# A change to a kernel

A Trainium2 kernel in Tile for eight cores. Each change is traced through the code before it is run; then its result is given, and at the end why.

## The inputs

From the reference program:

~~~python
kernel_name = 'mk_prb_d1_jaxref_r8_0e0523'
~~~

The reference program's inputs, by name, type and shape, before any split over the cores:

~~~text
L0_attn_x: bfloat16 [32, 256, 128]
L0_attn_Wq: bfloat16 [128, 128]
L0_attn_bq: bfloat16 [128]
L0_attn_Wk: bfloat16 [128, 128]
L0_attn_bk: bfloat16 [128]
L0_attn_Wv: bfloat16 [128, 128]
L0_attn_bv: bfloat16 [128]
L0_attn_Wl: bfloat16 [128, 128]
L0_attn_bl: bfloat16 [128]
L0_attn_Wo: bfloat16 [128, 128]
L0_attn_bo: bfloat16 [128]
L0_ffn_gate_w: bfloat16 [128, 8]
L0_ffn_gate_b: bfloat16 [8]
L0_ffn_w1: bfloat16 [8, 128, 512]
L0_ffn_b1: bfloat16 [8, 512]
L0_ffn_w2: bfloat16 [8, 512, 128]
L0_ffn_b2: bfloat16 [8, 128]
L0_ffn_ln_g: bfloat16 [128]
L0_ffn_ln_b: bfloat16 [128]
~~~

## The kernel

This version passes the check below.

~~~python
import numpy as np
import concourse.bass as bass
from concourse import mybir
from concourse.libnrt import PhysicalAddress, get_dma_mask_from_physical, logical_to_physical_core_id
dt = mybir.dt
AF = mybir.ActivationFunctionType
ALU = mybir.AluOpType
AX = mybir.AxisListType
BF, F32, I32 = dt.bfloat16, dt.float32, dt.int32
SHARD = ("core_a", "core_b", "hbm")
NT = 8
NB = 4
NS = 23
CSH = 40.0
def input_shard_spec():
    return {"L0_attn_x": (SHARD, None, None)}
def bc(ap, axis, shape):
    return ap.unsqueeze(axis).to_broadcast(shape)
def kernel(tc, ins, outs):
    nc = tc.nc
    out = outs[0][:, :, :]
    g = {k.replace("L0_attn_", "").replace("L0_ffn_", ""): v[tuple(slice(None) for _ in v.shape)] for k, v in ins.items()}
    from contextlib import ExitStack
    with ExitStack() as es:
        sp = es.enter_context(tc.sbuf_pool(name="sb", bufs=1))
        rot = es.enter_context(tc.sbuf_pool(name="rot", bufs=3))
        ps_s = es.enter_context(tc.psum_pool(name="ps_s", bufs=2))
        ps_al = es.enter_context(tc.psum_pool(name="ps_al", bufs=1))
        ps_g = es.enter_context(tc.psum_pool(name="ps_g", bufs=1))
        ps_y = es.enter_context(tc.psum_pool(name="ps_y", bufs=1))
        dp = es.enter_context(tc.tile_pool(name="dp", bufs=1, space=bass.MemoryType.DRAM))
        def T(shape, dtype=F32, name=None):
            return sp.tile(shape, dtype, name=name)
        nc.scalar.preload_act_table_set("natural_log_exp_and_others")
        x_sb = T([128, NT, 128], BF, "x_sb")
        xv = g["x"].rearrange("b (p h) d -> p b h d", h=2)
        x4 = x_sb[:].rearrange("p (b h) d -> p b h d", h=2)
        wk = T([128, 128], BF, "wk"); wl = T([128, 128], BF, "wl"); wq = T([128, 128], BF, "wq")
        wv = T([128, 128], BF, "wv"); wo = T([128, 128], BF, "wo"); gw = T([128, 8], BF, "gw")
        bcol = T([128, 3], BF, "bcol")
        nc.sync.dma_start(out=x4[:, 0:1], in_=xv[:, 0:1])
        nc.sync.dma_start(out=wk[:], in_=g["Wk"])
        nc.sync.dma_start(out=wl[:], in_=g["Wl"])
        nc.sync.dma_start(out=wq[:], in_=g["Wq"])
        nc.sync.dma_start(out=bcol[:, 0:1], in_=g["bq"].unsqueeze(1))
        nc.sync.dma_start(out=wv[:], in_=g["Wv"])
        nc.sync.dma_start(out=x4[:, 1:4], in_=xv[:, 1:4])
        nc.sync.dma_start(out=gw[:], in_=g["gate_w"])
        gbb = T([128, 8], BF, "gbb")
        nc.sync.dma_start(out=gbb[:], in_=g["gate_b"].partition_broadcast(128))
        w1 = T([128, 8, 512], BF, "w1"); w1r = T([128, 8, 512], BF, "w1r"); w2 = T([128, 8, 4, 128], BF, "w2")
        nc.sync.dma_start(out=w1[:], in_=g["w1"].rearrange("e d f -> d e f"))
        nc.sync.dma_start(out=w1r[:], in_=g["w1"][:, 127, :].partition_broadcast(128))
        nc.sync.dma_start(out=bcol[:, 1:2], in_=g["bv"].unsqueeze(1))
        nc.sync.dma_start(out=bcol[:, 2:3], in_=g["bl"].unsqueeze(1))
        nc.sync.dma_start(out=wo[:], in_=g["Wo"])
        crow = T([1, 3, 128], BF, "crow")
        for i, n in enumerate(("bo", "ln_b", "ln_g")):
            nc.sync.dma_start(out=crow[:, i, :], in_=g[n].unsqueeze(0))
        b2p = T([128, 8, 128], BF, "b2p")
        nc.vector.memset(b2p[:], 0.0)
        nc.sync.dma_start(out=b2p[0:1], in_=g["b2"].unsqueeze(0))
        xs = dp.tile([NT * 128, 128], BF, name="xs")
        def load_w2():
            nc.sync.dma_start(out=w2[:], in_=g["w2"].rearrange("e (c f) d -> f e c d", f=128))
        ident_np = np.eye(128, dtype=np.float32)
        ident = T([128, 128], BF, "ident")
        iop = T([128, 128], F32, "iop")
        nc.gpsimd.iota(iop[:], [[1, 128]], base=0, channel_multiplier=-1, allow_small_or_imprecise_dtypes=True)
        nc.vector.tensor_scalar(ident[:], iop[:], 0.0, None, op0=ALU.is_equal)
        utri = T([128, 128], BF, "utri")
        nc.vector.tensor_scalar(utri[:], iop[:], 0.0, None, op0=ALU.is_gt)
        ones = T([128, 128], BF, "ones")
        nc.vector.memset(ones[:], 1.0)
        iota8 = T([128, 8], F32, "iota8")
        nc.gpsimd.iota(iota8[:], [[1, 8]], base=0, channel_multiplier=0, allow_small_or_imprecise_dtypes=True)
        pcol = T([128, 1], I32, "pcol")
        nc.gpsimd.iota(pcol[:], [[0, 1]], base=0, channel_multiplier=1)
        pc2 = T([128, 1], I32, "pc2")
        nc.vector.tensor_scalar(pc2[:], pcol[:], 3, 3, op0=ALU.logical_shift_right, op1=ALU.bitwise_and)
        pc2f = T([128, 1], F32, "pc2f")
        nc.vector.tensor_copy(pc2f[:], pc2[:])
        msk = T([128, 4], F32, "msk"); mskb = T([128, 4], BF, "mskb")
        nc.vector.tensor_scalar(msk[:], iota8[:, 0:4], pc2f[:], None, op0=ALU.is_equal)
        nc.vector.tensor_scalar(mskb[:], iota8[:, 0:4], pc2f[:], None, op0=ALU.is_equal)
        pcolf = T([128, 1], F32, "pcolf")
        nc.vector.tensor_copy(pcolf[:], pcol[:])
        st = T([128, NT, 6], F32, "st"); mv = T([128, NT, 2], F32, "mv")
        lnv = T([128, NT], F32, "lnv"); rstd = T([128, NT], F32, "rstd")
        epsc = T([128, 1], F32, "epsc")
        nc.vector.memset(epsc[:], 1e-5)
        xn = T([128, NT, 128], BF, "xn")
        xnT = T([128, NT * 128], BF, "xnT")
        xT = T([128, NT * 128], BF, "xT")
        def stats(t0, t1):
            for t in range(t0, t1):
                nc.vector.bn_stats(st[:, t, :], x_sb[:, t, :])
            for t in range(t0, t1):
                nc.vector.bn_aggr(mv[:, t, :], st[:, t, :])
        def ln_rstd(t0, t1):
            nc.scalar.activation(lnv[:, t0:t1], mv[:, t0:t1, 1], AF.Ln, bias=epsc[:])
            nc.scalar.activation(rstd[:, t0:t1], lnv[:, t0:t1], AF.Exp, scale=-0.5)
        def ln_x(eng, t0, t1):
            for t in range(t0, t1):
                eng.tensor_scalar(xn[:, t, :], x_sb[:, t, :], mv[:, t, 0:1], rstd[:, t:t + 1],
                                  op0=ALU.subtract, op1=ALU.mult)
        def ln_t(t0, t1):
            p = ps_y.tile([128, t1 - t0, 128], BF, name="ptr", tag="y0")
            for t in range(t0, t1):
                nc.tensor.transpose(p[:, t - t0, :], xn[:, t, :], ident[:])
            nc.vector.tensor_copy(xnT[:, t0 * 128:t1 * 128], p[:].rearrange("p a b -> p (a b)"))
        wT = T([128, 2, 128], BF, "wT")
        wkl = T([128, 2, 128], BF, "wkl")
        bqc = T([128, 1], F32, "bqc")
        bvb = T([128, 128], BF, "bvb")
        def wprep():
            p = ps_g.tile([128, 2, 128], BF, name="pw", tag="g")
            nc.tensor.transpose(p[:, 0, :], wk[:], ident[:])
            nc.scalar.copy(wT[:, 0, :], p[:, 0, :])
            nc.vector.tensor_copy(bqc[:], bcol[:, 0:1])
            p2 = ps_al.tile([128, 256], F32, name="pw2", tag="al")
            nc.tensor.matmul(p2[:, 0:128], lhsT=wT[:, 0, :], rhs=wl[:], start=True, stop=True)
            nc.scalar.copy(wkl[:, 0, :], p2[:, 0:128])
        def wprep_v():
            p = ps_g.tile([128, 2, 128], BF, name="pwv", tag="g")
            nc.tensor.transpose(p[:, 1, :], wv[:], ident[:])
            nc.scalar.copy(wT[:, 1, :], p[:, 1, :])
            p2 = ps_al.tile([128, 256], F32, name="pwv2", tag="al")
            nc.tensor.matmul(p2[:, 128:256], lhsT=wT[:, 1, :], rhs=wl[:], start=True, stop=True)
            nc.scalar.copy(wkl[:, 1, :], p2[:, 128:256])
        qT = T([128, NT * 128], BF, "qT")
        kT = T([128, NT * 128], BF, "kT")
        kz = T([128, 4, NT * 128], BF, "kz")
        vx = T([128, NT, 16, 9], BF, "vx")
        nc.gpsimd.memset(vx[:, :, :, 8:9], 1.0)
        def proj_qk(b):
            s, e = b * 256, b * 256 + 256
            p = ps_y.tile([128, 512], F32, name="pk", tag="y1")
            p2 = p
            if b == 0:
                p2 = ps_y.tile([128, 512], F32, name="pq", tag="y0")
            nc.tensor.matmul(p[:, 0:256], lhsT=wkl[:, 0, :], rhs=xnT[:, s:e], start=True, stop=True)
            nc.tensor.matmul(p2[:, 256:512], lhsT=wq[:], rhs=xnT[:, s:e], start=True, stop=True)
            if b == 0:
                nc.scalar.activation(qT[:, s:e], p2[:, 256:512], AF.Identity, bias=bqc[:])
                nc.vector.tensor_scalar(kz[:, 0, s:e], p[:, 0:256], msk[:, 0:1], None, op0=ALU.mult)
                nc.scalar.copy(kT[:, s:e], p[:, 0:256])
                for i in range(1, 4):
                    nc.vector.tensor_scalar(kz[:, i, s:e], kT[:, s:e], msk[:, i:i + 1], None, op0=ALU.mult)
            else:
                nc.vector.tensor_copy(kT[:, s:e], p[:, 0:256])
                nc.vector.tensor_scalar(qT[:, s:e], p[:, 256:512], bqc[:], None, op0=ALU.add)
                for i in range(4):
                    nc.vector.tensor_scalar(kz[:, i, s:e], kT[:, s:e], msk[:, i:i + 1], None, op0=ALU.mult)
        def proj_v(b):
            pv = ps_y.tile([128, 512], F32, name="pv", tag="y1")
            for h in range(2):
                t = 2 * b + h
                nc.tensor.matmul(pv[:, h * 128:h * 128 + 128], lhsT=xnT[:, t * 128:t * 128 + 128],
                                 rhs=wkl[:, 1, :], start=True, stop=True)
            nc.vector.tensor_copy(vx[:, 2 * b:2 * b + 2, :, 0:8].rearrange("p t h d -> p (t h) d"),
                                  pv[:, 0:256].rearrange("p (a d) -> p a d", d=8))
        attnT = T([128, NB, 256], BF, "attnT")
        scale = 1.0 / np.sqrt(8.0)
        cshc = T([128, 1], F32, "cshc")
        nc.vector.memset(cshc[:], -CSH)
        def qk(b, u):
            jp, i = u // 4, u % 4
            s_ps = ps_s.tile([128, 2, 512], F32, name="s_ps", tag="s")
            for kb in range(2):
                for jj in range(2):
                    j = 2 * jp + jj
                    nc.tensor.matmul(s_ps[:, jj, kb * 256:kb * 256 + 256],
                                     lhsT=kz[32 * j:32 * j + 32, i, b * 256 + kb * 128:b * 256 + kb * 128 + 128],
                                     rhs=qT[32 * j:32 * j + 32, b * 256:b * 256 + 256], start=True, stop=True)
            P = rot.tile([128, 2, 512], BF, name="P", tag="P")
            nc.scalar.activation(P[:].rearrange("p a b -> p (a b)"), s_ps[:].rearrange("p a b -> p (a b)"),
                                 AF.Exp, scale=scale, bias=cshc[:])
            return P
        def av(b, u, P, o_ps):
            jp, i = u // 4, u % 4
            for jj in range(2):
                h = 4 * (2 * jp + jj) + i
                for qh in range(2):
                    for kb in range(2):
                        nc.tensor.matmul(o_ps[:, qh, h, :], lhsT=P[:, jj, kb * 256 + qh * 128:kb * 256 + qh * 128 + 128],
                                         rhs=vx[:, 2 * b + kb, h, :], start=(kb == 0), stop=(kb == 1))
        o_sb = T([128, NB, 2, 128], BF, "o_sb")
        def norm(b, o_ps):
            r = rot.tile([128, 2, 16], F32, name="rcp", tag="rcp")
            nc.vector.reciprocal(r[:], o_ps[:, :, :, 8])
            nc.vector.tensor_tensor(o_sb[:, b].rearrange("p t (h d) -> p (t h) d", d=8),
                                    o_ps[:, :, :, 0:8].rearrange("p t h d -> p (t h) d"),
                                    bc(r[:].rearrange("p t h -> p (t h)"), 2, [128, 32, 8]), op=ALU.mult)
        def norm_t(b):
            pt = ps_g.tile([128, 2, 128], BF, name="pot", tag="g")
            for h in range(2):
                nc.tensor.transpose(pt[:, h, :], o_sb[:, b, h, :], ident[:])
            nc.vector.tensor_copy(attnT[:, b, :], pt[:].rearrange("p a b -> p (a b)"))
        class Attn:
            def __init__(self, b, u):
                self.b, self.u = b, u
            def produce(self):
                self.P = qk(self.b, self.u)
            def consume(self):
                if self.u == 0:
                    als[self.b] = ps_al.tile([128, 2, 16, 9], F32, name="al", tag="al")
                av(self.b, self.u, self.P, als[self.b])
                if self.u == 7:
                    norm(self.b, als[self.b])
        als = {}
        iotaC = T([128, 8], F32, "iotaC")
        nc.gpsimd.iota(iotaC[:], [[128, 8]], base=0, channel_multiplier=0, allow_small_or_imprecise_dtypes=True)
        L8 = T([128, 8, 8], F32, "L8")
        nc.vector.tensor_tensor(L8[:], bc(iota8[:], 2, [128, 8, 8]), bc(iota8[:], 1, [128, 8, 8]), op=ALU.is_ge)
        iot23 = T([1, NS], F32, "iot23")
        nc.gpsimd.iota(iot23[:], [[1, NS]], base=0, channel_multiplier=0, allow_small_or_imprecise_dtypes=True)
        stok = T([128, NS], F32, "stok"); sprob = T([128, NS], F32, "sprob"); stok_i = T([128, NS], I32, "stok_i")
        xsl = T([128, NS, 128], BF, "xsl")
        iof = T([128, 128], F32, "iof")
        nc.gpsimd.iota(iof[:], [[1, 128]], base=0, channel_multiplier=0, allow_small_or_imprecise_dtypes=True)
        iob = T([128, 128], BF, "iob")
        nc.vector.tensor_copy(iob[:], iof[:])
        t128 = T([128, 16], F32, "t128")
        nc.gpsimd.iota(t128[:], [[0, 2], [128, NT]], base=0, channel_multiplier=0, allow_small_or_imprecise_dtypes=True)
        eid_i = T([1, NS], I32, "eid_i")
        prob = T([128, 2, NT], F32, "prob")
        S3 = [128, NT, 8]
        S4 = [128, 2, NT, 8]
        S8 = [128, 8, 8]
        R = {}
        def xt_t():
            p = ps_y.tile([128, NT, 128], BF, name="ptr2", tag="y0")
            for t in range(NT):
                nc.tensor.transpose(p[:, t, :], x_sb[:, t, :], ident[:])
            nc.vector.tensor_copy(xT[:], p[:].rearrange("p a b -> p (a b)"))
        def route_gate():
            pg = R["pg"] = ps_y.tile([128, 512], F32, name="pg", tag="y1")
            for t in range(NT):
                nc.tensor.matmul(pg[:, t * 8:t * 8 + 8], lhsT=xT[:, t * 128:t * 128 + 128], rhs=gw[:], start=True, stop=True)
            nc.tensor.matmul(pg[:, 64:72], lhsT=ones[:], rhs=gw[:], start=True, stop=True)
        cs = T([128, 8], F32, "cs"); lg = T(S3, F32, "lg"); lg2 = T(S3, F32, "lg2"); lg3 = T(S3, F32, "lg3"); lg4 = T(S3, F32, "lg4")
        mx = T(S3, F32, "mx"); mi = T(S3, dt.uint32, "mi"); mif = T([128, 2, NT], F32, "mif")
        oh = T(S4, F32, "oh"); cum = T(S3, BF, "cum"); dv = T([128, NT], F32, "dv"); ex = T([128, NT], F32, "ex")
        ex1 = T([128, NT], F32, "ex1")
        def route_top():
            pg = R["pg"]
            nc.vector.tensor_copy(cs[:], pg[:, 64:72])
            nc.vector.tensor_tensor(lg[:], bc(mv[:, :, 0], 2, S3), bc(cs[:], 1, S3), op=ALU.mult)
            nc.vector.tensor_tensor(lg2[:], pg[:, 0:64].rearrange("p (t e) -> p t e", e=8), lg[:], op=ALU.subtract)
            nc.vector.tensor_tensor(lg3[:], lg2[:], bc(rstd[:], 2, S3), op=ALU.mult)
            nc.vector.tensor_tensor(lg4[:], lg3[:], bc(gbb[:], 1, S3), op=ALU.add)
            for t in range(NT):
                nc.vector.max(mx[:, t, :], lg4[:, t, :])
            for t in range(NT):
                nc.vector.max_index(mi[:, t, :], mx[:, t, :], lg4[:, t, :])
            nc.vector.tensor_tensor(dv[:], mx[:, :, 1], mx[:, :, 0], op=ALU.subtract)
            nc.vector.tensor_copy(mif[:], mi[:].rearrange("p t k -> p k t")[:, 0:2, :])
            nc.scalar.activation(ex[:], dv[:], AF.Exp, scale=1.0 / 0.9)
            nc.vector.tensor_tensor(oh[:].rearrange("p k t e -> p (k t) e"),
                                    bc(mif[:].rearrange("p k t -> p (k t)"), 2, [128, 16, 8]),
                                    bc(iota8[:], 1, [128, 16, 8]), op=ALU.is_equal)
            nc.vector.tensor_tensor(cum[:], oh[:, 0], oh[:, 1], op=ALU.add)
        def route_count():
            c2 = cum[:].rearrange("p t e -> p (t e)")
            pn = R["pn"] = ps_g.tile([128, 512], F32, name="pn", tag="g")
            for t in range(NT):
                nc.tensor.matmul(pn[:, 0:8], lhsT=ones[:], rhs=cum[:, t, :], start=(t == 0), stop=(t == NT - 1))
            pp = R["pp"] = ps_y.tile([128, 512], F32, name="pp", tag="y1")
            nc.tensor.matmul(pp[:, 0:64], lhsT=utri[:], rhs=c2, start=True, stop=False)
            for t in range(1, NT):
                nc.tensor.matmul(pp[:, 8 * t:64], lhsT=ones[:], rhs=c2[:, 0:64 - 8 * t], start=False, stop=(t == NT - 1))
        nn = T([128, 8], F32, "nn"); ccm = T(S8, F32, "ccm"); ct = T([128, 8], F32, "ct"); cl = T(S8, F32, "cl")
        en = T([128, 8], F32, "en"); sbt = T([128, 8], F32, "sbt"); pos = T(S3, F32, "pos"); po = T(S4, F32, "po")
        sl = T([128, 16], F32, "sl"); sl_i = T([128, 16], I32, "sl_i"); lt = T([128, 2, 16], I32, "lt"); ltf = T([128, 2, 16], F32, "ltf")
        ohl = T([128, 16, 128], BF, "ohl"); oht = T([128, 16, NS], BF, "oht"); rr = T([128, 16, 3, NS], BF, "rr")
        ee = T([1, NS, 8], F32, "ee"); ef = T([1, NS], F32, "ef")
        def route_slot():
            pn, pp = R["pn"], R["pp"]
            nc.vector.tensor_copy(nn[:], pn[:, 0:8])
            nc.vector.tensor_tensor(ccm[:], bc(nn[:], 2, S8), bc(iotaC[:], 1, S8), op=ALU.is_gt)
            nc.vector.tensor_reduce(ct[:], ccm[:], AX.X, ALU.add)
            nc.vector.tensor_tensor(cl[:], bc(ct[:], 1, S8), L8[:], op=ALU.mult)
            nc.vector.tensor_reduce(en[:], cl[:], AX.X, ALU.add)
            nc.vector.tensor_tensor(sbt[:], en[:], ct[:], op=ALU.subtract)
            nc.vector.scalar_tensor_tensor(pos[:], bc(sbt[:], 1, S3), 128.0, pp[:, 0:64].rearrange("p (t e) -> p t e", e=8),
                                           op0=ALU.mult, op1=ALU.add)
            nc.vector.tensor_tensor(po[:], oh[:], bc(pos[:], 1, S4), op=ALU.mult)
            nc.vector.tensor_reduce(sl[:], po[:].rearrange("p k t e -> p (k t) e"), AX.X, ALU.add)
            nc.vector.tensor_copy(sl_i[:], sl[:])
            nc.vector.tensor_scalar(lt[:, 0, :], sl_i[:], 127, None, op0=ALU.bitwise_and)
            nc.vector.tensor_scalar(lt[:, 1, :], sl_i[:], 7, None, op0=ALU.logical_shift_right)
            nc.vector.tensor_scalar(ex1[:], ex[:], 1.0, None, op0=ALU.add)
            nc.vector.tensor_copy(ltf[:], lt[:])
            nc.vector.reciprocal(prob[:, 0, :], ex1[:])
            nc.vector.tensor_tensor(oht[:], bc(ltf[:, 1, :], 2, [128, 16, NS]), bc(iof[:, 0:NS], 1, [128, 16, NS]), op=ALU.is_equal)
            nc.vector.tensor_tensor(prob[:, 1, :], prob[:, 0, :], ex[:], op=ALU.mult)
            nc.vector.tensor_scalar(rr[:, :, 0, :], oht[:], pcolf[:], None, op0=ALU.mult)
            nc.vector.tensor_tensor(rr[:, :, 1, :], oht[:], bc(t128[:], 2, [128, 16, NS]), op=ALU.mult)
            nc.vector.tensor_tensor(rr[:, :, 2, :], oht[:], bc(prob[:].rearrange("p k t -> p (k t)"), 2, [128, 16, NS]), op=ALU.mult)
            for kt in range(16):
                nc.vector.tensor_scalar(ohl[:, kt, :], iob[:], ltf[:, 0, kt:kt + 1], None, op0=ALU.is_equal)
        tlo = T([128, NS], F32, "tlo")
        def route_list():
            pz = R["pz"] = ps_y.tile([128, 3, NS], F32, name="pz", tag="y1")
            for kt in range(16):
                nc.tensor.matmul(pz[:].rearrange("p a n -> p (a n)"), lhsT=ohl[:, kt, :], rhs=rr[:, kt].rearrange("p a n -> p (a n)"),
                                 start=(kt == 0), stop=(kt == 15))
            nc.vector.tensor_copy(tlo[:], pz[:, 0, :])
            nc.vector.tensor_tensor(stok_i[:], tlo[:], pz[:, 1, :], op=ALU.add)
            for i in range(NS):
                nc.gpsimd.indirect_dma_start(xsl[:, i, :], None, xs[:], bass.IndirectOffsetOnAxis(stok_i[:, i:i + 1], 0))
            nc.vector.tensor_copy(stok[:], stok_i[:])
            nc.vector.tensor_copy(sprob[:], pz[:, 2, :])
            nc.vector.tensor_tensor(ee[:], bc(iot23[:], 2, [1, NS, 8]), bc(en[0:1, :], 1, [1, NS, 8]), op=ALU.is_ge)
            nc.vector.tensor_reduce(ef[:], ee[:], AX.X, ALU.add)
            nc.vector.tensor_scalar(eid_i[:], ef[:], 7.0, None, op0=ALU.min)
        w1f = T([128, 8, 512], BF, "w1f")
        w1v = w1f[:].rearrange("p e f -> p (e f)")
        w2f = w2[:].rearrange("p e c d -> p (e c d)")
        b2f = b2p[:].rearrange("p e d -> p (e d)")
        xgT = T([128, NS, 128], BF, "xgT")
        nc.gpsimd.memset(xgT[96:128], 1.0)
        hT = T([128, NS, 512], BF, "hT")
        ye = T([128, NS, 128], BF, "ye")
        iot_t = T([128, 1024], dt.float16, "iot_t")
        nc.gpsimd.iota(iot_t[:], [[1, 1024]], base=0, channel_multiplier=0, allow_small_or_imprecise_dtypes=True)
        def w1prep(a, z):
            for e in range(a, z):
                nc.vector.tensor_tensor(w1f[:, e, :], w1[:, e, :], w1r[:, e, :], op=ALU.subtract)
        def w1bias():
            nc.sync.dma_start(out=w1f[127:128, :, :], in_=g["b1"].unsqueeze(0))
        def gather(a, z):
            p = ps_g.tile([128, 4, 128], BF, name="pxg", tag="g")
            for i in range(a, z):
                nc.tensor.transpose(p[:, i - a, :], xsl[:, i, :], ident[:])
            nc.vector.tensor_copy(xgT[0:127, a:z, :], p[0:127, 0:z - a, :])
        class Ffn:
            def __init__(self, a, z):
                self.a, self.z = a, z
            def produce(self):
                a, z = self.a, self.z
                h_ps = ps_s.tile([128, 2, 512], F32, name="h_ps", tag="s")
                for i in range(a, z):
                    v = nc.tensor.value_load(eid_i[0:1, i:i + 1], min_val=0, max_val=7)
                    for c in range(4):
                        nc.tensor.matmul(h_ps[:, i - a, c * 128:c * 128 + 128], lhsT=w1v[:, bass.ds(v * 512 + c * 128, 128)],
                                         rhs=xgT[:, i, :], start=True, stop=True)
                nc.scalar.activation(hT[:, a:z, :].rearrange("p a b -> p (a b)"), h_ps[:, 0:z - a].rearrange("p a b -> p (a b)"), AF.Gelu)
            def consume(self):
                down(self.a, self.z)
        def down(a, z):
            ye_ps = ps_g.tile([128, 4, 128], F32, name="ye_ps", tag="g")
            for i in range(a, z):
                v = nc.tensor.value_load(eid_i[0:1, i:i + 1], min_val=0, max_val=7)
                for c in range(4):
                    nc.tensor.matmul(ye_ps[:, i - a, :], lhsT=hT[:, i, c * 128:c * 128 + 128],
                                     rhs=w2f[:, bass.ds(v * 512 + c * 128, 128)], start=(c == 0), stop=False)
                nc.tensor.matmul(ye_ps[:, i - a, :], lhsT=ones[:], rhs=b2f[:, bass.ds(v * 128, 128)], start=False, stop=True)
            nc.vector.tensor_copy(ye[:, a:z, :], ye_ps[:, 0:z - a, :])
        def combine(i, yy):
            cm = rot.tile([128, 1024], BF, name="cm", tag="cm")
            nc.vector.tensor_scalar(cm[:], iot_t[:], stok[:, i:i + 1], sprob[:, i:i + 1], op0=ALU.is_equal, op1=ALU.mult)
            for t in range(NT):
                nc.tensor.matmul(yy[t // 4][:, t % 4, :], lhsT=cm[:, t * 128:t * 128 + 128], rhs=ye[:, i, :],
                                 start=(i == 0 and t % 4 == 0), stop=(i == NS - 1), skip_group_check=True)
        zz = T([128, NT, 128], F32, "zz")
        gB = T([128, 128], F32, "gB"); cB = T([128, 128], F32, "cB")
        xc = T([128, NT, 128], F32, "xc")
        def consts():
            p0 = ps_g.tile([128, 8], F32, name="pbv", tag="g")
            nc.tensor.matmul(p0[:, 0:1], lhsT=wl[:], rhs=bcol[:, 1:2], start=True, stop=True)
            blf = T([128, 1], F32, "blf"); bvlc = T([128, 1], F32, "bvlc")
            nc.vector.tensor_copy(blf[:], bcol[:, 2:3])
            nc.vector.tensor_scalar(bvlc[:], p0[:, 0:1], blf[:], None, op0=ALU.add)
            nc.vector.tensor_scalar(bvb[:], ones[:], bvlc[:], None, op0=ALU.mult)
            p = ps_g.tile([128, 512], F32, name="pc", tag="g")
            nc.tensor.matmul(p[:, 0:128], lhsT=ones[0:1, :], rhs=crow[0:1, 2, :], start=True, stop=True)
            nc.tensor.matmul(p[:, 128:256], lhsT=bvb[:], rhs=wo[:], start=True, stop=False)
            nc.tensor.matmul(p[:, 128:256], lhsT=ones[0:1, :], rhs=crow[0:1, 0, :], start=False, stop=False)
            nc.tensor.matmul(p[:, 128:256], lhsT=ones[0:1, :], rhs=crow[0:1, 1, :], start=False, stop=True)
            nc.vector.tensor_copy(gB[:], p[:, 0:128])
            nc.vector.tensor_copy(cB[:], p[:, 128:256])
            nc.gpsimd.tensor_tensor(xc[:], x_sb[:], bc(cB[:], 1, [128, NT, 128]), op=ALU.add)
        st2 = T([128, NT, 6], F32, "st2"); mv2 = T([128, NT, 2], F32, "mv2")
        lv = T([128, NT], F32, "lv2"); rs = T([128, NT], F32, "rs2")
        zn = T([128, NT, 128], F32, "zn")
        def ffn_ln(yy):
            for t in range(NT):
                nc.vector.bn_stats(st2[:, t, :], yy[t // 4][:, t % 4, :])
                nc.vector.bn_aggr(mv2[:, t, :], st2[:, t, :])
            nc.scalar.activation(lv[:], mv2[:, :, 1], AF.Ln, bias=epsc[:])
            nc.scalar.activation(rs[:], lv[:], AF.Exp, scale=-0.5)
            for t in range(NT):
                nc.vector.tensor_scalar(zn[:, t, :], yy[t // 4][:, t % 4, :], mv2[:, t, 0:1], rs[:, t:t + 1],
                                        op0=ALU.subtract, op1=ALU.mult)
                if t % 2:
                    s2 = slice(t - 1, t + 1)
                    nc.gpsimd.tensor_tensor(zn[:, s2, :], zn[:, s2, :], bc(gB[:], 1, [128, 2, 128]), op=ALU.mult)
                    nc.gpsimd.tensor_tensor(zz[:, s2, :], zn[:, s2, :], xc[:, s2, :], op=ALU.add)
        mine = [T([128, 256], BF, f"mine{b}") for b in range(NB)]
        every = [T([128, 7, 256], BF, f"every{b}") for b in range(NB)]
        for b in range(NB):
            nc.vector.memset(every[b][:], 0.0)
        ov = out.rearrange("(r b) (p h) d -> b p r (h d)", b=NB, h=2)
        def final(b, cc):
            p = ps_g.tile([128, 512], F32, name="po", tag="g")
            for h in range(2):
                nc.tensor.matmul(p[:, h * 128:h * 128 + 128], lhsT=attnT[:, b, h * 128:h * 128 + 128], rhs=wo[:], start=True, stop=True)
            nc.vector.tensor_tensor(mine[b][:], p[:, 0:256], zz[:, 2 * b:2 * b + 2, :].rearrange("p a d -> p (a d)"), op=ALU.add)
            for arm in tc.SwitchCoreId([mybir.EngineType.Pool], n=128):
                lg = arm.logical
                rank = lg % 8
                phys = [logical_to_physical_core_id(lg - rank + r, arm.node_id_4, trn_type="TRN2") for r in range(8)]
                masks = [get_dma_mask_from_physical(phys[r], phys[0]) for r in range(8)]
                if rank == 0:
                    if b == 0:
                        cc.wait_entry_barrier(synchronizes=[e[:] for e in every])
                    cc.wait_inc(cc.sems[b], sum(bin(m).count("1") for m in masks[1:]), acquire=[every[b][:]])
                else:
                    pa = PhysicalAddress.from_phys(phys[0])
                    cc.remote_dma(every[b][:, rank - 1, :], mine[b][:], remote_sem=cc.sems[b], pid=pa.pnc,
                                  routing_id=pa.rid, dma_engine_mask=masks[rank])
            nc.sync.dma_start(out=ov[b][:, 0, :], in_=mine[b][:])
            nc.sync.dma_start(out=ov[b][:, 1:8, :], in_=every[b][:])
        def store_xs():
            nc.sync.dma_start(out=xs[:].rearrange("(t p) r -> p t r", p=128), in_=xn[:])
        yy = []
        def open_y():
            yy.append(ps_y.tile([128, 4, 128], F32, name="y0", tag="y0"))
            yy.append(ps_y.tile([128, 4, 128], F32, name="y1", tag="y1"))
        def comb(i):
            if not yy:
                open_y()
            combine(i, yy)
        EXPSET = "natural_log_exp_and_others"
        ffn_at = list(range(0, NS, 2))
        NA = 4
        jobs = [Attn(b, u) for b in range(2) for u in range(8)]
        jobs += [Ffn(a, min(a + 2, NS)) for a in ffn_at[:NA]]
        jobs += [Attn(2, u) for u in range(8)]
        jobs += [Ffn(a, min(a + 2, NS)) for a in ffn_at[NA:]]
        jobs += [Attn(3, u) for u in range(8)]
        nj = len(jobs)
        nA, n2, nB, n3 = 16, 16 + NA, 24 + NA, 24 + len(ffn_at)
        fill = {n: [] for n in range(nj)}
        def at(n, f, *a):
            fill[n].append((f, a))
        at(0, stats, 2, 8)
        at(0, xt_t)
        at(0, ln_rstd, 2, 8)
        at(0, route_gate)
        at(0, ln_x, nc.gpsimd, 4, 8)
        at(1, route_top)
        at(1, ln_x, nc.vector, 2, 4)
        at(1, store_xs)
        at(2, route_count)
        at(2, ln_t, 2, 4)
        at(3, proj_qk, 1)
        at(3, route_slot)
        at(4, proj_v, 1)
        at(5, load_w2)
        at(6, route_list)
        at(8, norm_t, 0)
        for q in range(4):
            at(8 + q, w1prep, 2 * q, 2 * q + 2)
        at(11, w1bias)
        at(11, ln_t, 4, 8)
        at(12, proj_qk, 2)
        at(12, proj_v, 2)
        at(13, proj_qk, 3)
        at(13, proj_v, 3)
        at(13, gather, 0, 4)
        at(15, consts)
        at(15, gather, 4, 8)
        at(17, norm_t, 1)
        at(n2, gather, 8, 12)
        at(n2 + 3, gather, 12, 16)
        at(n2 + 6, gather, 16, 20)
        at(nB, gather, 20, 23)
        for k in range(2 * NA):
            at(n2 + k, comb, k)
        at(nB + 1, norm_t, 2)
        at(nB, comb, 8) if False else None
        k = 2 * NA
        for n in range(n3, nj):
            for _ in range(2):
                if k < NS:
                    at(n, comb, k)
                    k += 1
        stats(0, 2)
        ln_rstd(0, 2)
        wprep()
        ln_x(nc.vector, 0, 2)
        ln_t(0, 2)
        proj_qk(0)
        def prod(n):
            if n in (nA, nB):
                nc.scalar.preload_act_table_set("gelu_and_others")
            if n in (n2, n3):
                nc.scalar.preload_act_table_set(EXPSET)
            jobs[n].produce()
        prod(0)
        wprep_v()
        prod(1)
        proj_v(0)
        with tc.collective(replica_groups=[list(range(8))], shared_outs=[e[:] for e in every], sems=NB) as cc:
            for n in range(nj):
                if n + 2 < nj:
                    prod(n + 2)
                jobs[n].consume()
                for f, a in fill[n]:
                    f(*a)
            while k < NS:
                comb(k)
                k += 1
            ffn_ln(yy)
            norm_t(3)
            for b in range(4):
                final(b, cc)
~~~

## The check

Each version is built for the chip and then run in the instruction-level simulator with its race detector on. The run must end, and the outputs must be finite and agree with the reference within bounds. A version can fail by a data race, a semaphore race, a deadlock, NaN or inf, wrong values, a read of memory that it has not written, or a refusal by the build. The simulator fills memory that was never written with NaN and refuses most reads of bytes that still belong to an earlier tile. Tile gives a tile its slot at its first write; tiles of one tag take their slots in the order in which the code first writes them, while other ready work may be reordered; a deadlock over slots is found when the kernel is built.

## Change 1, to the kernel above

~~~diff
--- before.py
+++ after.py
@@ -266,7 +266,7 @@
             pn = R["pn"] = ps_g.tile([128, 512], F32, name="pn", tag="g")
             for t in range(NT):
                 nc.tensor.matmul(pn[:, 0:8], lhsT=ones[:], rhs=cum[:, t, :], start=(t == 0), stop=(t == NT - 1))
-            pp = R["pp"] = ps_y.tile([128, 512], F32, name="pp", tag="y1")
+            pp = R["pp"] = pn[:, 128:192]
             nc.tensor.matmul(pp[:, 0:64], lhsT=utri[:], rhs=c2, start=True, stop=False)
             for t in range(1, NT):
                 nc.tensor.matmul(pp[:, 8 * t:64], lhsT=ones[:], rhs=c2[:, 0:64 - 8 * t], start=False, stop=(t == NT - 1))
@@ -488,33 +488,35 @@
                 if k < NS:
                     at(n, comb, k)
                     k += 1
-        stats(0, 2)
-        ln_rstd(0, 2)
-        wprep()
-        ln_x(nc.vector, 0, 2)
-        ln_t(0, 2)
-        proj_qk(0)
-        def prod(n):
-            if n in (nA, nB):
-                nc.scalar.preload_act_table_set("gelu_and_others")
-            if n in (n2, n3):
-                nc.scalar.preload_act_table_set(EXPSET)
-            jobs[n].produce()
-        prod(0)
-        wprep_v()
-        prod(1)
-        proj_v(0)
-        with tc.collective(replica_groups=[list(range(8))], shared_outs=[e[:] for e in every], sems=NB) as cc:
-            for n in range(nj):
-                if n + 2 < nj:
-                    prod(n + 2)
-                jobs[n].consume()
-                for f, a in fill[n]:
-                    f(*a)
-            while k < NS:
-                comb(k)
-                k += 1
-            ffn_ln(yy)
-            norm_t(3)
-            for b in range(4):
-                final(b, cc)
+        E = mybir.EngineType
+        with tc.manual_schedule(engines={E.PE, E.Activation, E.DVE, E.Pool}):
+            stats(0, 2)
+            ln_rstd(0, 2)
+            wprep()
+            ln_x(nc.vector, 0, 2)
+            ln_t(0, 2)
+            proj_qk(0)
+            def prod(n):
+                if n in (nA, nB):
+                    nc.scalar.preload_act_table_set("gelu_and_others")
+                if n in (n2, n3):
+                    nc.scalar.preload_act_table_set(EXPSET)
+                jobs[n].produce()
+            prod(0)
+            wprep_v()
+            prod(1)
+            proj_v(0)
+            with tc.collective(replica_groups=[list(range(8))], shared_outs=[e[:] for e in every], sems=NB) as cc:
+                for n in range(nj):
+                    if n + 2 < nj:
+                        prod(n + 2)
+                    jobs[n].consume()
+                    for f, a in fill[n]:
+                        f(*a)
+                while k < NS:
+                    comb(k)
+                    k += 1
+                ffn_ln(yy)
+                norm_t(3)
+                for b in range(4):
+                    final(b, cc)
~~~

### Trace

1. The diff, in order.
 - Hunk 1: in `route_count`, `pp` stops being its own `ps_y` tile of tag "y1" and becomes `pn[:, 128:192]`, a view of the `ps_g` tile of tag "g" (one bank, bufs=1).
 - Hunk 2: the driver code is indented under `tc.manual_schedule(engines={E.PE, E.Activation, E.DVE, E.Pool})`. The calls and their order stay the same. SP is not in the set. No shape, semaphore or input is altered.

2. Legality of the view. `pn` is [128,512] F32, 2048 bytes per partition, exactly one bank. Columns 128:192 are bytes 512 to 767. `pp[:, 0:64]` fits in the view's 64 columns. `pp[:, 8 * t:64]` for t=1 is columns 136:192, for t=4 160:192 and for t=7 184:192, with rhs widths 56, 32 and 8, equal to the outputs. The read `pp[:, 0:64].rearrange("p (t e) -> p t e", e=8)` gives [128,8,8]. No bound is crossed.

3. Accumulation in the shared bank. Does the `start=True` of `pp` harm `pn`? The `pn` loop issues t=0 with start and t=7 with stop, all on columns 0:8, before the first `pp` matmul. The Trainium skill's PSUM page states that the first matmul of a group clears bits over the whole 2 KiB bank and leaves data alone, so a closed group keeps its sums, and that PSUM writes land in issue order. The `pp` start then writes 128:192 and sets their bits, and each later `start=False` matmul adds inside that range. No `pn` matmul follows, so no partial sum is overwritten. The values of `nn` and `pp` are as before.

4. Bank conflict. `route_slot` begins with `nc.vector.tensor_copy(nn[:], pn[:, 0:8])`. Could this VectorE read run while TensorE still writes columns 128:192 of the same bank? Both are accesses to one tensor, and Tile orders same-bank accesses of two engines within a tensor. All `pp` matmuls precede the copy in the code, so the copy waits for t=7 of `pp`. The later read in `pos` takes only one PSUM input, since `sbt` is in SBUF. The question closes on the single tensor `pn`.

5. In-order engines and slots. The suspicion is that a fixed order can deadlock where a tile of a bufs=1 tag is first written before the code's last reader of the previous tile. The old code had such a place: at n=3 `proj_qk(1)` takes "y1" for `pk` before `route_slot` reads the old `pp` of "y1". With DVE in program order, `kT`'s copy would wait for PE, PE for the slot, and the slot for `pos` behind that copy. Hunk 1 removes that holder from "y1". Every other tag needs the same test.

6. Tag "y1", in order: `pk` (b=0) is read by `kz`/`kT` in the same function; `pv` is read in `proj_v(0)`; `pg` is written at n=0 and read at n=1 by `cs` and `lg2`, and the n=0 and n=1 fills hold no other "y1" tile in between. Then come `pk` at n=3, `pv` at n=4, `pz` at n=6 (its readers sit in `route_list`), pairs at 12 and 13, and `open_y` at n2=20. Nothing takes "y1" after 20. No reader lies behind a successor.

7. Tag "y0": `ptr` in `ln_t(0, 2)`, `pq`, `ptr2` at n=0, `ptr` at n=2, `ptr` at n=11, then `y0` at 20. Each of the first five is copied out in its own function. The last is held to `ffn_ln`, with no later user.

8. Tag "g": `pw` and `pwv` are finished by their ACT copies. `pn` is written at n=2 and last read at n=3. Is a "g" tile taken between? The remaining n=2 fill is `ln_t(2, 4)` on "y0"; n=3 runs `prod(5)`, `consume` of job 3, which uses only "al", and `proj_qk(1)` on "y1". The next "g" is `norm_t(0)` at n=8. Later `pxg`, `pbv`, `pc`, `pot`, `ye_ps` and `po` are each read out before the next is created; in `consts` the reader of `p0` is the `bvlc` line, ahead of `pc`.

9. Tags "al", "s", "P", "cm". `pw2` and `pwv2` are read at once. `al` for b=0 ends with `norm` at job 7, before job 8 opens the next; b=2 runs jobs 20 to 27 and b=3 36 to 43. "s" has two slots, and each is read by the ACT instruction in its own `produce`. "P" has three: at n=0 tiles 0, 1, 2 are live, and `prod(3)` at n=1 follows `consume` of job 0. At the end, `prod(43)` at n=41 follows job 40's consume. `cm` is finished within `combine`. None of these can form a cycle.

10. Is data produced before use when nothing may be moved?
 - `prod(8)` runs at n=6, after `proj_qk(1)` at 3; `prod(20)` at 18 follows 12.
 - `prod(16)` at n=14 needs slots 0,1 from `gather(0,4)` at 13; `prod(18)` at 16 needs `gather(4,8)` at 15; `prod(28)` at 26 needs 8,9, gathered at 20; `prod(34)` at 32 needs 20 and 21, gathered at 28.
 - `comb(0)` at 20 reads `ye` from job 16; `comb(8)` at 36 reads job 28's.
 - `w1bias` at 11 follows the last `w1prep`.

 Every consumer stands after its producer in the code.

11. SP and the tail. SP loads have no dependence on a later compute instruction; `store_xs` needs `xn`, finished in program order by n=1, and the Pool gathers at n=6 need it. In `final`, PE and DVE make `mine[b]` without waiting on a remote result: only the Pool of rank 0 executes `cc.wait_inc`, and its earlier work (`xc`, `zz`) is already behind it. The other ranks send after their own `mine[b]`. So a blocked Pool on rank 0 holds up no other engine's remaining compute. How `manual_schedule` treats the `SwitchCoreId` blocks is not printed.

12. Activation sets. ACT order is now literal: gelu is loaded by `prod(16)`, the four Gelu calls follow, and EXPSET is loaded by `prod(20)`; the same holds at 28 and 36. The fills run at n=14 to 17 issue no ACT function of the other set, and `ffn_ln`'s Ln and Exp come after 36. No function meets the wrong set.

13. Weighing. The riskiest new access is the VectorE read of `pn` and `pp` in one bank, closed by both being views of one tile whose PE writes all precede the reads. The order hazard on "y1" is taken away by the line `pp = R["pp"] = pn[:, 128:192]`, and the tag walk finds no second one. What remains open is how the builder takes core-switch blocks in a manual region. The forecast is a pass.

Verdict before the run: it passes the check (chance of passing: 80 in 100).

### Result

The version passed the check.

## Why change 1 passed

A near version deadlocked:

~~~text
concourse.bass_interp.DeadlockException: Deadlock detected!
Tile pk_478 (needed by I-479, InstMatmult from kernel.py::142) is waiting for a slot of tag 'y1' of pool 'ps_y' (bufs=1); all of that tag's slots are held by pp_450.
If the tiles on a line above must be live at the same time, raise bufs= for their tag or give some of them another tag.
Core 0, ins I-480, InstMatmult from kernel.py::143 deadlocked waiting for instruction I-479, InstMatmult from kernel.py::142 to start in instruction I-480
Core 0, ins I-481, InstTensorCopy from kernel.py::151 deadlocked waiting for instruction I-479, InstMatmult from kernel.py::142 to complete in instruction I-481
[cut]
~~~

From that version to this one:

~~~diff
--- before.py
+++ after.py
@@ -267,5 +267,5 @@
             for t in range(NT):
                 nc.tensor.matmul(pn[:, 0:8], lhsT=ones[:], rhs=cum[:, t, :], start=(t == 0), stop=(t == NT - 1))
-            pp = R["pp"] = ps_y.tile([128, 512], F32, name="pp", tag="y1")
+            pp = R["pp"] = pn[:, 128:192]
             nc.tensor.matmul(pp[:, 0:64], lhsT=utri[:], rhs=c2, start=True, stop=False)
             for t in range(1, NT):
~~~

The weak place is tag "y1" once `tc.manual_schedule` keeps PE and DVE in code order. `ps_y` has one slot per tag, and `proj_qk(1)` at n=3 takes "y1" for `pk` before `route_slot`, also at n=3, reads `pp`.

In the near version `pp` was itself a "y1" tile. The message says `pk_478` waits for the slot held by `pp_450`, and the tensor copy I-481 waits for matmul I-479. The last reader of `pp`, the `pos` line, stands behind that copy in DVE's code order, which closes the cycle.

`pp = R["pp"] = pn[:, 128:192]` takes `pp` out of "y1". The previous holder is then `pg`, whose readers `cs` and `lg2` run at n=1. `pn` holds "g" from n=2 until `route_slot`; the next "g" tile is `pot` in `norm_t(0)` at n=8.

The shared bank also holds. The `pn` sums are complete before the `pp` start, and the Trainium skill's PSUM page says such a start clears bits, not data. Both are views of one tile, so the VectorE reads are ordered after the PE writes. In the first kernel DVE work could be reordered, so the old `pp` was safe there.

On a chip. No chip run of this version is shown, and a pass in the simulator leaves that open.

The trace in hindsight. The forecast was right. Step 5 decided it: it derived the `pk`/`pp` cycle that the near version's message names, and steps 6 to 9 found no second one.

Step 11 is false in "only the Pool of rank 0 executes `cc.wait_inc`" and "a blocked Pool on rank 0". By default that call executes nothing and holds no engine; later reads and writes of `every[b]` on that core wait, here the SP store `ov[b][:, 1:8, :]`. Its conclusion, that the remaining compute is not held up, stands.

The other counts hold, among them jobs 20 to 27 and 36 to 43, and widths 56, 32 and 8. The open doubt about core-switch blocks in a manual region is settled for build and simulator by the pass.

To carry over. When engines are pinned to code order, walk each single-slot tag and check that the last reader of the old tile comes in the code before the next tile's first write. When a tile becomes a view of another's PSUM bank, check that the other accumulation group is complete before the new start and that the host tag stays free until the last read.
